# A change to a kernel

A Trainium2 kernel in raw Bass. Each change is traced through the code before it is run; then its result is given, and at the end why.

## The inputs

From the reference program:

~~~python
kernel_name = 'mk_adj_resnorm_d1_adj_r2_b98219'
_drawn_inputs = setup_inputs
def setup_inputs(seed: int=0):
    np.random.seed(seed)
    _w = jnp.asarray
    def _rec_inputs():
        import jax
        import jax.numpy as jnp
        _gk = jax.random.key(seed)
        x = -8.776e-05 + 1 * jax.random.normal(jax.random.fold_in(_gk, 1), (10000, 128), jnp.float32)
        _a = jax.random.bernoulli(jax.random.fold_in(_gk, 2), 0.0016, (10000, 10000))
        _a = jnp.logical_or(_a, jnp.eye(10000, dtype=bool))
        _af = _a.astype(jnp.float32)
        _af = _af * jax.random.uniform(jax.random.fold_in(_gk, 3), (10000, 10000), jnp.float32, 0.05, 1)
        adj = _af
        return (x, adj)
    x, adj = _rec_inputs()
    def _L0_gnn_setup():
        import jax, jax.numpy as jnp
        import numpy as np
        N_USER = 10000
        N_ITEM = 10000
        HID = 128
        key = jax.random.key(seed)
        k1, k2, k3, k4, k5, k6, k7 = jax.random.split(key, 7)
        scale = 1.0 / np.sqrt(HID)
        return {'user_feat': jax.random.normal(k1, (N_USER, HID), dtype=jnp.float32), 'item_feat': jax.random.normal(k2, (N_ITEM, HID), dtype=jnp.float32), 'adj': jax.random.uniform(k3, (N_USER, N_ITEM), dtype=jnp.float32), 'W_item': jax.random.uniform(k4, (HID, HID), dtype=jnp.float32, minval=-scale, maxval=scale), 'b_item': jax.random.uniform(k5, (HID,), dtype=jnp.float32, minval=-scale, maxval=scale), 'W_user': jax.random.uniform(k6, (HID, HID), dtype=jnp.float32, minval=-scale, maxval=scale), 'b_user': jax.random.uniform(k7, (HID,), dtype=jnp.float32, minval=-scale, maxval=scale)}
    _L0_gnn_all = _L0_gnn_setup()
    _L0_gnn_in = {k: v for k, v in _L0_gnn_all.items() if k in ('item_feat', 'W_item', 'b_item', 'W_user', 'b_user')}
    del _L0_gnn_all
    return {'x': x, 'adj': adj, 'L0_gnn_item_feat': _L0_gnn_in['item_feat'], 'L0_gnn_W_item': _L0_gnn_in['W_item'], 'L0_gnn_b_item': _L0_gnn_in['b_item'], 'L0_gnn_W_user': _L0_gnn_in['W_user'], 'L0_gnn_b_user': _L0_gnn_in['b_user']}
def setup_inputs(seed=0):
    import zlib
    import numpy as np
    out = dict(_drawn_inputs(seed))
    spreads = {}
    factors = {}
    for name, (base, spread) in spreads.items():
        noise = np.random.default_rng([zlib.crc32(name.encode()), seed]).standard_normal(out[name].shape)
        drawn = base * np.exp(spread * noise) if base else spread * noise
        out[name] = jnp.asarray(drawn.astype(out[name].dtype))
    for name, factor in factors.items():
        out[name] = (out[name] * factor).astype(out[name].dtype)
    return out
~~~

## The kernel

This version passes the check below.

~~~python
from contextlib import ExitStack
import concourse.bass as bass
from concourse import mybir
F32 = mybir.dt.float32
F32R = mybir.dt.float32r
ALU = mybir.AluOpType
ACT = mybir.ActivationFunctionType
P = 128
N_USER = 10000
N_ITEM = 10000
HID = 128
EPS = 1e-5
WIDE = 512
NARROW = N_USER % WIDE
GROUPS = N_USER // WIDE + 1
BLOCKS = 4
FULL = N_ITEM // P
TAIL = N_ITEM - FULL * P
CHUNKS = FULL + 2
PER_TILE = 4
TILES = CHUNKS // PER_TILE
LAST = TILES - 1
LAST_FULL = FULL - LAST * PER_TILE
AT_TAIL, AT_USER, AT_FULL = 0, 1, 2
STEPS = TILES + 1
ADJ_RING = 5
PART_RING = 4
ITEM_RING = 2
H_RING = 3
LOOP_PAIRS = (GROUPS - 4) // 2
RELU_AT = 4
ADD_X_AT = 5
TURN_AT = 7
STATS_AT, MOMENTS_AT = 8, 9
STD_AT = 11
RSTD_AT, SHIFT_AT = 12, 13
NORM_AT = 15
LOAD_X_AT = 10
STORE_AT = 2
def later(g, n):
    return not isinstance(g, int) or g >= n
def width(g):
    return NARROW if isinstance(g, int) and g == GROUPS - 1 else WIDE
def adj_count(g, t):
    return g * 16 * (TILES // ADJ_RING) + 16 * (t // ADJ_RING + 1)
def steps_to(g, t):
    if t < 0:
        return steps_to(g - 1, TILES + t)
    return g * STEPS + t + 1 + (1 if t == LAST else 0)
def item_chunks(t):
    return PER_TILE if t < LAST else LAST_FULL + 1
def chunk(t, c):
    if t < LAST:
        return t * PER_TILE + c
    return {AT_TAIL: FULL, AT_USER: FULL + 1}.get(c, t * PER_TILE + c - AT_FULL)
def gnn_kernel(nc, adj_t, adj_tail, x_t, adj_narrow, tail_narrow, x_narrow, item_t, w_item_t, b_item, w_user_t, b_user, out):
    with ExitStack() as ctx:
        def sb(name, shape, dt=F32):
            return ctx.enter_context(nc.sbuf_tensor(name, shape, dt))
        def psum(name, shape):
            return ctx.enter_context(nc.psum_tensor(name, shape, F32))
        def sem(name):
            return ctx.enter_context(nc.semaphore(name))
        adj = sb("adj", [P, ADJ_RING, PER_TILE, WIDE])
        adj_hi = sb("adj_hi", [P, PART_RING, PER_TILE, WIDE], F32R)
        adj_lo = sb("adj_lo", [P, PART_RING, PER_TILE, WIDE], F32R)
        xg = sb("xg", [P, WIDE])
        h_hi = sb("h_hi", [P, CHUNKS, HID], F32R)
        h_lo = sb("h_lo", [P, CHUNKS, HID], F32R)
        h_full = sb("h_full", [P, H_RING, PER_TILE, HID])
        items = sb("items", [P, ITEM_RING, PER_TILE * P])
        w_item = sb("w_item", [P, HID])
        w_user = sb("w_user", [P, HID])
        bias_item = sb("bias_item", [P, HID])
        bias_user = sb("bias_user", [P, 1])
        eps = sb("eps", [P, 1])
        ident = sb("ident", [P, P])
        relu_t = sb("relu_t", [P, WIDE])
        z_t = sb("z_t", [P, BLOCKS, P])
        stats = sb("stats", [P, BLOCKS, 6])
        moments = sb("moments", [P, BLOCKS, 2])
        std = sb("std", [P, BLOCKS])
        rstd = sb("rstd", [P, BLOCKS])
        shift = sb("shift", [P, BLOCKS])
        normed = sb("normed", [P, BLOCKS, HID])
        acc = [psum(f"acc{i}", [P, 512]) for i in range(2)]
        z_ps = psum("z_ps", [P, BLOCKS, HID])
        h_ps = [psum(f"h_ps{i}", [P, PER_TILE, HID]) for i in range(2)]
        adj_landed = [sem(f"adj_landed{i}") for i in range(ADJ_RING)]
        item_landed = [sem(f"item_landed{i}") for i in range(ITEM_RING)]
        tail_landed = sem("tail_landed")
        x_landed = sem("x_landed")
        weights_landed = sem("weights_landed")
        out_stored = sem("out_stored")
        ident_zeroed = sem("ident_zeroed")
        ident_ready = sem("ident_ready")
        pads_ready = sem("pads_ready")
        h_product = sem("h_product")
        tail_zeroed = sem("tail_zeroed")
        h_full_made = sem("h_full_made")
        w_hi_made = sem("w_hi_made")
        w_lo_made = sem("w_lo_made")
        h_hi_made = sem("h_hi_made")
        h_lo_made = sem("h_lo_made")
        hi_made = sem("hi_made")
        lo_made = sem("lo_made")
        tile_done = sem("tile_done")
        relu_done = sem("relu_done")
        z_added = sem("z_added")
        z_turned = sem("z_turned")
        stats_done = sem("stats_done")
        moments_done = sem("moments_done")
        std_done = sem("std_done")
        rstd_done = sem("rstd_done")
        shift_done = sem("shift_done")
        out_ready = sem("out_ready")
        block = ctx.enter_context(nc.Block())
        @block.sync
        def _(sp):
            def load_items(t):
                if t >= ITEM_RING:
                    sp.wait_ge(h_product, t - ITEM_RING + 1)
                n = min(PER_TILE * P, N_ITEM - t * PER_TILE * P)
                sp.dma_start(items[:, t % ITEM_RING, 0:n],
                             item_t[:, t * PER_TILE * P:t * PER_TILE * P + n]).then_inc(item_landed[t % ITEM_RING], 16)
            def load_adj(g, t):
                if later(g, 1) or t >= ADJ_RING:
                    sp.wait_ge(lo_made, steps_to(g, t - ADJ_RING))
                n = PER_TILE if t < LAST else LAST_FULL
                u = width(g)
                tail_rows = adj_tail[g] if u == WIDE else tail_narrow
                full_rows = adj_t[g] if u == WIDE else adj_narrow
                if t == LAST:
                    sp.dma_start(adj[0:TAIL, t % ADJ_RING, AT_TAIL, 0:u], tail_rows).then_inc(tail_landed, 16)
                sp.dma_start(adj[:, t % ADJ_RING, PER_TILE - n:PER_TILE, 0:u],
                             full_rows[:, t * PER_TILE:t * PER_TILE + n, :]).then_inc(adj_landed[t % ADJ_RING], 16)
            def load_x(g):
                if later(g, 1):
                    sp.wait_ge(z_added, g)
                u = width(g)
                sp.dma_start(xg[:, 0:u], x_t[g] if u == WIDE else x_narrow).then_inc(x_landed, 16)
            def store(g):
                sp.wait_ge(out_ready, g + 1)
                sp.dma_start(out[g], normed[:, :, :]).then_inc(out_stored, 16)
            def load_group(g):
                for t in range(TILES):
                    if t == STORE_AT and later(g, 2):
                        store(g - 2)
                    if t == LOAD_X_AT:
                        load_x(g)
                    load_adj(g, t)
            sp.dma_start(w_item[:, :], w_item_t).then_inc(weights_landed, 16)
            load_items(0)
            sp.dma_start(bias_item[:, :], b_item.rearrange("(a n) -> a n", a=1).to_broadcast([P, HID])).then_inc(weights_landed, 16)
            load_items(1)
            sp.dma_start(w_user[:, :], w_user_t).then_inc(weights_landed, 16)
            sp.dma_start(bias_user[:, :], b_user.rearrange("(p a) -> p a", a=1)).then_inc(weights_landed, 16)
            for t in range(TILES):
                if t >= ITEM_RING:
                    load_items(t)
                if t == LOAD_X_AT:
                    load_x(0)
                load_adj(0, t)
            load_group(1)
            with sp.Fori(1, LOOP_PAIRS + 1) as i:
                load_group(2 * i)
                load_group(2 * i + 1)
            load_group(GROUPS - 2)
            load_group(GROUPS - 1)
            store(GROUPS - 2)
            store(GROUPS - 1)
            sp.wait_ge(out_stored, 16 * GROUPS)
        @block.tensor
        def _(pe):
            def project_items(t):
                pe.wait_ge(item_landed[t % ITEM_RING], 16 * (t // ITEM_RING + 1))
                if t >= 2:
                    pe.wait_ge(h_full_made, t - 1)
                for c in range(item_chunks(t)):
                    m = min(P, N_ITEM - (t * PER_TILE + c) * P)
                    mm = nc.tensor.matmul(h_ps[t % 2][0:m, c, :], items[:, t % ITEM_RING, c * P:c * P + m],
                                          w_item[:, :], start=True, stop=True)
                mm.then_inc(h_product, 1)
            def tile_product(g, t, parity):
                s = t % PART_RING
                u = width(g)
                into = acc[parity][:, 0:u]
                parts = [(range(PER_TILE), steps_to(g, t))]
                if t == LAST:
                    parts = [(range(AT_FULL), steps_to(g, t) - 1), (range(AT_FULL, PER_TILE), steps_to(g, t))]
                for places, steps in parts:
                    pe.wait_ge(hi_made, steps)
                    for c in places:
                        k = chunk(t, c)
                        nc.tensor.matmul(into, h_hi[:, k, :], adj_hi[:, s, c, 0:u], start=(k == 0), stop=False)
                        nc.tensor.matmul(into, h_lo[:, k, :], adj_hi[:, s, c, 0:u], start=False, stop=False)
                    pe.wait_ge(lo_made, steps)
                    for c in places:
                        mm = nc.tensor.matmul(into, h_hi[:, chunk(t, c), :], adj_lo[:, s, c, 0:u],
                                              start=False, stop=(t == LAST and c == PER_TILE - 1))
                mm.then_inc(tile_done, 1)
            def turn_back(g):
                pe.wait_ge(z_added, g + 1)
                if later(g, 1):
                    pe.wait_ge(out_ready, g)
                for b in range(BLOCKS):
                    mm = nc.tensor.transpose(z_ps[:, b, :], z_t[:, b, :], ident[:, :])
                mm.then_inc(z_turned, 1)
            def group(g, parity):
                if later(g, 2):
                    pe.wait_ge(relu_done, g - 1)
                for t in range(TILES):
                    if t == TURN_AT:
                        turn_back(g - 1)
                    tile_product(g, t, parity)
            pe.wait_ge(weights_landed, 64)
            project_items(0)
            project_items(1)
            for t in range(TILES):
                if t + 2 < TILES:
                    project_items(t + 2)
                if t == LAST:
                    pe.wait_ge(w_lo_made, 1)
                pe.wait_ge(h_lo_made, t + 1)
                tile_product(0, t, 0)
            pe.wait_ge(ident_ready, 1)
            pe.wait_ge(pads_ready, 1)
            group(1, 1)
            with pe.Fori(1, LOOP_PAIRS + 1) as i:
                group(2 * i, 0)
                group(2 * i + 1, 1)
            group(GROUPS - 2, 0)
            group(GROUPS - 1, 1)
            turn_back(GROUPS - 1)
        @block.scalar
        def _(act):
            def split_hi(g, t):
                a, s = t % ADJ_RING, t % PART_RING
                u = width(g)
                start = 0
                if later(g, 1) or t >= PART_RING:
                    act.wait_ge(tile_done, g * TILES + t - PART_RING + 1)
                if t == LAST:
                    act.wait_ge(tail_landed, 16 * (g + 1))
                    nc.scalar.copy(adj_hi[:, s, AT_TAIL, 0:u], adj[:, a, AT_TAIL, 0:u])
                    act.wait_ge(x_landed, 16 * (g + 1))
                    nc.scalar.copy(adj_hi[:, s, AT_USER, 0:u], xg[:, 0:u]).then_inc(hi_made, 1)
                    start = AT_FULL
                act.wait_ge(adj_landed[a], adj_count(g, t))
                nc.scalar.copy(adj_hi[:, s, start:, 0:u], adj[:, a, start:, 0:u]).then_inc(hi_made, 1)
            def relu(g, parity):
                act.wait_ge(tile_done, (g + 1) * TILES)
                if later(g, 1):
                    act.wait_ge(z_added, g)
                u = width(g)
                nc.scalar.activation(relu_t[:, 0:u], acc[parity][:, 0:u], ACT.Relu,
                                     bias=bias_user[:, 0:1]).then_inc(relu_done, 1)
            def deviation(g):
                act.wait_ge(moments_done, g + 1)
                nc.scalar.activation(std[:, :], moments[:, :, 1], ACT.Sqrt, bias=eps[:, 0:1]).then_inc(std_done, 1)
            def normalise(g):
                act.wait_ge(shift_done, g + 1)
                if later(g, 1):
                    act.wait_ge(out_stored, 16 * g)
                for b in range(BLOCKS):
                    ins = nc.scalar.activation(normed[:, b, :], z_ps[:, b, :], ACT.Identity,
                                               bias=shift[:, b:b + 1], scale=rstd[:, b:b + 1])
                ins.then_inc(out_ready, 1)
            def group(g, parity):
                for t in range(TILES):
                    split_hi(g, t)
                    if t == RELU_AT:
                        relu(g - 1, 1 - parity)
                    if t == STD_AT:
                        deviation(g - 1)
                    if t == NORM_AT:
                        normalise(g - 1)
            act.wait_ge(weights_landed, 64)
            nc.scalar.copy(h_hi[:, CHUNKS - 1, :], w_user[:, :]).then_inc(w_hi_made, 1)
            act.wait_ge(pads_ready, 1)
            for t in range(TILES):
                split_hi(0, t)
                act.wait_ge(h_full_made, t + 1)
                n = item_chunks(t)
                nc.scalar.copy(h_hi[:, t * PER_TILE:t * PER_TILE + n, :],
                               h_full[:, t % H_RING, 0:n, :]).then_inc(h_hi_made, 1)
            group(1, 1)
            with act.Fori(1, LOOP_PAIRS + 1) as i:
                group(2 * i, 0)
                group(2 * i + 1, 1)
            group(GROUPS - 2, 0)
            group(GROUPS - 1, 1)
            relu(GROUPS - 1, 1)
            deviation(GROUPS - 1)
            normalise(GROUPS - 1)
        @block.gpsimd
        def _(pool):
            nc.gpsimd.memset(ident[:, :], 0.0).then_inc(ident_zeroed, 1)
            pool.wait_ge(ident_zeroed, 1)
            nc.gpsimd.affine_select(out=ident[:, :], in_=ident[:, :], compare_op=ALU.not_equal, fill=1.0,
                                    base=0, pattern=[[-1, P]], channel_multiplier=1).then_inc(ident_ready, 1)
            pool.wait_ge(w_hi_made, 1)
            nc.gpsimd.tensor_tensor(h_lo[:, CHUNKS - 1, :], w_user[:, :], h_hi[:, CHUNKS - 1, :].bitcast(F32),
                                    ALU.subtract).then_inc(w_lo_made, 1)
            for t in range(TILES):
                n = item_chunks(t)
                k = t * PER_TILE
                pool.wait_ge(h_hi_made, t + 1)
                nc.gpsimd.tensor_tensor(h_lo[:, k:k + n, :], h_full[:, t % H_RING, 0:n, :],
                                        h_hi[:, k:k + n, :].bitcast(F32), ALU.subtract).then_inc(h_lo_made, 1)
        @block.vector
        def _(dve):
            def add_item_bias(t):
                n = item_chunks(t)
                s = t % H_RING
                if t >= H_RING:
                    dve.wait_ge(h_lo_made, t - H_RING + 1)
                if t == LAST:
                    n -= 1
                    nc.vector.memset(h_full[:, s, n, :], 0.0).then_inc(tail_zeroed, 1)
                    dve.wait_ge(tail_zeroed, 1)
                dve.wait_ge(h_product, t + 1)
                ins = nc.vector.tensor_tensor(h_full[:, s, 0:n, :], h_ps[t % 2][:, 0:n, :],
                                              bias_item[:, None, :].to_broadcast([P, n, HID]), ALU.add)
                if t == LAST:
                    ins = nc.vector.tensor_tensor(h_full[0:TAIL, s, n, :], h_ps[t % 2][0:TAIL, n, :],
                                                  bias_item[0:TAIL, :], ALU.add)
                ins.then_inc(h_full_made, 1)
            def split_lo(g, t):
                a, s = t % ADJ_RING, t % PART_RING
                u = width(g)
                start = 0
                if t == LAST:
                    dve.wait_ge(hi_made, steps_to(g, t) - 1)
                    nc.vector.tensor_tensor(adj_lo[:, s, AT_TAIL, 0:u], adj[:, a, AT_TAIL, 0:u],
                                            adj_hi[:, s, AT_TAIL, 0:u].bitcast(F32), ALU.subtract)
                    nc.vector.tensor_tensor(adj_lo[:, s, AT_USER, 0:u], xg[:, 0:u],
                                            adj_hi[:, s, AT_USER, 0:u].bitcast(F32),
                                            ALU.subtract).then_inc(lo_made, 1)
                    start = AT_FULL
                dve.wait_ge(hi_made, steps_to(g, t))
                nc.vector.tensor_tensor(adj_lo[:, s, start:, 0:u], adj[:, a, start:, 0:u],
                                        adj_hi[:, s, start:, 0:u].bitcast(F32), ALU.subtract).then_inc(lo_made, 1)
            def add_x(g):
                dve.wait_ge(relu_done, g + 1)
                if later(g, 1):
                    dve.wait_ge(z_turned, g)
                u = width(g)
                nc.vector.tensor_tensor(z_t[:, :, 0:u // BLOCKS],
                                        relu_t[:, 0:u].rearrange("p (b n) -> p b n", b=BLOCKS),
                                        xg[:, 0:u].rearrange("p (b n) -> p b n", b=BLOCKS),
                                        ALU.add).then_inc(z_added, 1)
            def statistics(g):
                dve.wait_ge(z_turned, g + 1)
                for b in range(BLOCKS):
                    ins = nc.vector.bn_stats(stats[:, b, :], z_ps[:, b, :])
                ins.then_inc(stats_done, 1)
            def aggregate(g):
                if later(g, 1):
                    dve.wait_ge(out_ready, g)
                dve.wait_ge(stats_done, g + 1)
                dve.nop(nofuse=True)
                for b in range(BLOCKS):
                    ins = nc.vector.bn_aggr(moments[:, b, :], stats[:, b, :])
                ins.then_inc(moments_done, 1)
            def reciprocal(g):
                dve.wait_ge(std_done, g + 1)
                nc.vector.reciprocal(rstd[:, :], std[:, :]).then_inc(rstd_done, 1)
            def mean_shift(g):
                dve.wait_ge(rstd_done, g + 1)
                nc.vector.scalar_tensor_tensor(out=shift[:, :], in0=moments[:, :, 0], scalar=-1.0,
                                               in1=rstd[:, :], op0=ALU.mult, op1=ALU.mult).then_inc(shift_done, 1)
            def group(g):
                for t in range(TILES):
                    split_lo(g, t)
                    if t == ADD_X_AT:
                        add_x(g - 1)
                    if t == STATS_AT:
                        statistics(g - 1)
                    if t == MOMENTS_AT:
                        aggregate(g - 1)
                    if t == RSTD_AT:
                        reciprocal(g - 1)
                    if t == SHIFT_AT:
                        mean_shift(g - 1)
            nc.vector.memset(eps[:, :], EPS)
            nc.vector.memset(z_t[:, :, :], 0.0).then_inc(pads_ready, 1)
            dve.wait_ge(pads_ready, 1)
            dve.wait_ge(weights_landed, 64)
            add_item_bias(0)
            add_item_bias(1)
            for t in range(TILES):
                split_lo(0, t)
                if t + 2 < TILES:
                    add_item_bias(t + 2)
            group(1)
            with dve.Fori(1, LOOP_PAIRS + 1) as i:
                group(2 * i)
                group(2 * i + 1)
            group(GROUPS - 2)
            group(GROUPS - 1)
            add_x(GROUPS - 1)
            statistics(GROUPS - 1)
            aggregate(GROUPS - 1)
            reciprocal(GROUPS - 1)
            mean_shift(GROUPS - 1)
def kernel(x, adj, L0_gnn_item_feat, L0_gnn_W_item, L0_gnn_b_item, L0_gnn_W_user, L0_gnn_b_user):
    import numpy as np
    import concourse.bacc as bacc
    from concourse.bass_utils import run_bass_kernel_spmd
    full = FULL * P
    wide = N_USER - NARROW
    adj, x = np.asarray(adj), np.asarray(x)
    groups = adj[:wide].reshape(GROUPS - 1, WIDE, N_ITEM)
    arrays = {
        "adj_t": np.ascontiguousarray(groups[:, :, :full].reshape(GROUPS - 1, WIDE, FULL, P).transpose(0, 3, 2, 1)),
        "adj_tail": np.ascontiguousarray(groups[:, :, full:].transpose(0, 2, 1)),
        "x_t": np.ascontiguousarray(x[:wide].reshape(GROUPS - 1, WIDE, HID).transpose(0, 2, 1)),
        "adj_narrow": np.ascontiguousarray(adj[wide:, :full].reshape(NARROW, FULL, P).transpose(2, 1, 0)),
        "tail_narrow": np.ascontiguousarray(adj[wide:, full:].T),
        "x_narrow": np.ascontiguousarray(x[wide:].T),
        "item_t": np.ascontiguousarray(np.asarray(L0_gnn_item_feat).T),
        "w_item_t": np.ascontiguousarray(np.asarray(L0_gnn_W_item).T),
        "b_item": np.ascontiguousarray(L0_gnn_b_item),
        "w_user_t": np.ascontiguousarray(np.asarray(L0_gnn_W_user).T),
        "b_user": np.ascontiguousarray(L0_gnn_b_user),
    }
    nc = bacc.Bacc("TRN2", target_bir_lowering=False, num_devices=1)
    args = [nc.dram_tensor(n, v.shape, mybir.dt.from_np(v.dtype), kind="ExternalInput").ap() for n, v in arrays.items()]
    out = nc.dram_tensor("out", (GROUPS, P, BLOCKS, HID), F32, kind="ExternalOutput").ap()
    gnn_kernel(nc, *args, out)
    r = run_bass_kernel_spmd(nc, [arrays], core_ids=[0])
    got = r.results[0]["out"]
    return np.concatenate([got[:-1].transpose(0, 2, 1, 3).reshape(wide, HID),
                           got[-1, :NARROW // BLOCKS].transpose(1, 0, 2).reshape(NARROW, HID)])
~~~

## The check

Each version is built for the chip and then run in the instruction-level simulator with its race detector on. The run must end, and the outputs must be finite and agree with the reference within bounds. A version can fail by a data race, a semaphore race, a deadlock, NaN or inf, wrong values, a read of memory that it has not written, or a refusal by the build. The simulator fills memory that was never written with NaN and refuses most reads of bytes that still belong to an earlier tile. The race detector takes semaphore waits and drains, with what follows from them, as order. Queue order serves between TensorE's matmuls and transposes, except in the row-tile case below; on another engine it does not order a compute instruction's write after an earlier compute instruction's read, whatever the distance. It also counts as data races, when nothing orders them, two engines on one PSUM bank and 32-partition quadrant, reads included; two matmuls from different row tiles of one tiling mode into one bank and quadrant; and two Pool instructions in which different Q7 cores both read or both write the same 16 partitions, the cores being counted from each operand's start partition. A wait on an engine's compute instruction covers its earlier compute instructions. Most reads of SBUF or PSUM bytes last written under another tensor's name are refused, padding included.

## Change 1, to the kernel above

~~~diff
--- before.py
+++ after.py
@@ -13,21 +13,27 @@
 WIDE = 512
 NARROW = N_USER % WIDE
 GROUPS = N_USER // WIDE + 1
-BLOCKS = 4
+LOOP_PAIRS = (GROUPS - 4) // 2
+BLOCKS = WIDE // P
 FULL = N_ITEM // P
 TAIL = N_ITEM - FULL * P
-CHUNKS = FULL + 2
+USER = FULL
 PER_TILE = 4
-TILES = CHUNKS // PER_TILE
+TILES = (FULL + 2) // PER_TILE
 LAST = TILES - 1
 LAST_FULL = FULL - LAST * PER_TILE
-AT_TAIL, AT_USER, AT_FULL = 0, 1, 2
+AT_USER, AT_FULL = 1, 2
+PACK_HI, PACK_LO, PACK_HI_AGAIN = 0, 32, 64
+PACKS = (PACK_HI, PACK_LO, PACK_HI_AGAIN)
+HALVES = ((0, 2), (2, PER_TILE))
 STEPS = TILES + 1
 ADJ_RING = 5
 PART_RING = 4
-ITEM_RING = 2
-H_RING = 3
-LOOP_PAIRS = (GROUPS - 4) // 2
+ITEM_RING = 4
+H_RING = 4
+H_PS_RING = 4
+LEAD = 4
+WARM = 7
 RELU_AT = 4
 ADD_X_AT = 5
 TURN_AT = 7
@@ -41,19 +47,28 @@
     return not isinstance(g, int) or g >= n
 def width(g):
     return NARROW if isinstance(g, int) and g == GROUPS - 1 else WIDE
+def blocks(g):
+    return -(-width(g) // P)
 def adj_count(g, t):
     return g * 16 * (TILES // ADJ_RING) + 16 * (t // ADJ_RING + 1)
 def steps_to(g, t):
     if t < 0:
         return steps_to(g - 1, TILES + t)
-    return g * STEPS + t + 1 + (1 if t == LAST else 0)
-def item_chunks(t):
-    return PER_TILE if t < LAST else LAST_FULL + 1
+    return g * STEPS + t + 2 + (1 if t == LAST else 0)
+def full_chunks(t):
+    return PER_TILE if t < LAST else LAST_FULL
 def chunk(t, c):
     if t < LAST:
         return t * PER_TILE + c
-    return {AT_TAIL: FULL, AT_USER: FULL + 1}.get(c, t * PER_TILE + c - AT_FULL)
-def gnn_kernel(nc, adj_t, adj_tail, x_t, adj_narrow, tail_narrow, x_narrow, item_t, w_item_t, b_item, w_user_t, b_user, out):
+    return USER if c == AT_USER else t * PER_TILE + c - AT_FULL
+def parts(g, t):
+    steps = steps_to(g, t)
+    if t == LAST:
+        return [(range(AT_USER, AT_FULL), steps - 1), (range(AT_FULL, PER_TILE), steps)]
+    if t == 0 and not later(g, 1):
+        return [(range(*HALVES[0]), steps - 1), (range(*HALVES[1]), steps)]
+    return [(range(PER_TILE), steps)]
+def gnn_kernel(nc, adj_t, adj_tail, x_t, adj_narrow, tail_narrow, x_narrow, item_t, weights, out):
     with ExitStack() as ctx:
         def sb(name, shape, dt=F32):
             return ctx.enter_context(nc.sbuf_tensor(name, shape, dt))
@@ -64,44 +79,56 @@
         adj = sb("adj", [P, ADJ_RING, PER_TILE, WIDE])
         adj_hi = sb("adj_hi", [P, PART_RING, PER_TILE, WIDE], F32R)
         adj_lo = sb("adj_lo", [P, PART_RING, PER_TILE, WIDE], F32R)
+        tail_in = sb("tail_in", [P, WIDE])
+        tail_pack = sb("tail_pack", [P, WIDE], F32R)
         xg = sb("xg", [P, WIDE])
-        h_hi = sb("h_hi", [P, CHUNKS, HID], F32R)
-        h_lo = sb("h_lo", [P, CHUNKS, HID], F32R)
+        h_hi = sb("h_hi", [P, USER + 1, HID], F32R)
+        h_lo = sb("h_lo", [P, USER + 1, HID], F32R)
+        h_pack = sb("h_pack", [P, HID], F32R)
         h_full = sb("h_full", [P, H_RING, PER_TILE, HID])
         items = sb("items", [P, ITEM_RING, PER_TILE * P])
-        w_item = sb("w_item", [P, HID])
-        w_user = sb("w_user", [P, HID])
+        w_all = sb("w_all", [P, 2 * HID + 2])
         bias_item = sb("bias_item", [P, HID])
-        bias_user = sb("bias_user", [P, 1])
         eps = sb("eps", [P, 1])
         ident = sb("ident", [P, P])
-        relu_t = sb("relu_t", [P, WIDE])
-        z_t = sb("z_t", [P, BLOCKS, P])
         stats = sb("stats", [P, BLOCKS, 6])
         moments = sb("moments", [P, BLOCKS, 2])
         std = sb("std", [P, BLOCKS])
         rstd = sb("rstd", [P, BLOCKS])
         shift = sb("shift", [P, BLOCKS])
-        normed = sb("normed", [P, BLOCKS, HID])
+        items_tail = items[:, LAST % ITEM_RING, LAST_FULL * P:LAST_FULL * P + P]
+        z_t = items[:, 0, :]
+        normed = items[:, 1, :].rearrange("p (b n) -> p b n", b=BLOCKS)
+        w_item = w_all[:, 0:HID]
+        w_user = w_all[:, HID:2 * HID]
+        bias_user = w_all[:, 2 * HID:2 * HID + 1]
+        b_item = w_all[:, 2 * HID + 1:2 * HID + 2]
         acc = [psum(f"acc{i}", [P, 512]) for i in range(2)]
         z_ps = psum("z_ps", [P, BLOCKS, HID])
-        h_ps = [psum(f"h_ps{i}", [P, PER_TILE, HID]) for i in range(2)]
+        h_ps = [psum(f"h_ps{i}", [P, PER_TILE, HID]) for i in range(H_PS_RING)]
+        bias_ps = psum("bias_ps", [P, HID])
         adj_landed = [sem(f"adj_landed{i}") for i in range(ADJ_RING)]
+        half_landed = sem("half_landed")
         item_landed = [sem(f"item_landed{i}") for i in range(ITEM_RING)]
+        items_tail_landed = sem("items_tail_landed")
         tail_landed = sem("tail_landed")
         x_landed = sem("x_landed")
         weights_landed = sem("weights_landed")
         out_stored = sem("out_stored")
         ident_zeroed = sem("ident_zeroed")
         ident_ready = sem("ident_ready")
+        items_tail_zeroed = sem("items_tail_zeroed")
+        tail_in_zeroed = sem("tail_in_zeroed")
         pads_ready = sem("pads_ready")
+        bias_spread = sem("bias_spread")
+        bias_ready = sem("bias_ready")
         h_product = sem("h_product")
-        tail_zeroed = sem("tail_zeroed")
         h_full_made = sem("h_full_made")
         w_hi_made = sem("w_hi_made")
         w_lo_made = sem("w_lo_made")
         h_hi_made = sem("h_hi_made")
         h_lo_made = sem("h_lo_made")
+        h_pack_made = sem("h_pack_made")
         hi_made = sem("hi_made")
         lo_made = sem("lo_made")
         tile_done = sem("tile_done")
@@ -120,20 +147,30 @@
             def load_items(t):
                 if t >= ITEM_RING:
                     sp.wait_ge(h_product, t - ITEM_RING + 1)
-                n = min(PER_TILE * P, N_ITEM - t * PER_TILE * P)
+                n = full_chunks(t) * P
                 sp.dma_start(items[:, t % ITEM_RING, 0:n],
                              item_t[:, t * PER_TILE * P:t * PER_TILE * P + n]).then_inc(item_landed[t % ITEM_RING], 16)
+            def load_items_tail():
+                sp.wait_ge(items_tail_zeroed, 1)
+                for at in PACKS:
+                    sp.dma_start(items_tail[:, at:at + TAIL], item_t[:, FULL * P:N_ITEM]).then_inc(items_tail_landed, 16)
             def load_adj(g, t):
                 if later(g, 1) or t >= ADJ_RING:
                     sp.wait_ge(lo_made, steps_to(g, t - ADJ_RING))
-                n = PER_TILE if t < LAST else LAST_FULL
+                n = full_chunks(t)
                 u = width(g)
                 tail_rows = adj_tail[g] if u == WIDE else tail_narrow
                 full_rows = adj_t[g] if u == WIDE else adj_narrow
                 if t == LAST:
-                    sp.dma_start(adj[0:TAIL, t % ADJ_RING, AT_TAIL, 0:u], tail_rows).then_inc(tail_landed, 16)
+                    if not later(g, 1):
+                        sp.wait_ge(tail_in_zeroed, 1)
+                    for at in PACKS:
+                        sp.dma_start(tail_in[at:at + TAIL, 0:u], tail_rows).then_inc(tail_landed, 16)
                 sp.dma_start(adj[:, t % ADJ_RING, PER_TILE - n:PER_TILE, 0:u],
                              full_rows[:, t * PER_TILE:t * PER_TILE + n, :]).then_inc(adj_landed[t % ADJ_RING], 16)
+            def load_first_halves():
+                for (a, b), landed in zip(HALVES, (half_landed, adj_landed[0])):
+                    sp.dma_start(adj[:, 0, a:b, :], adj_t[0, :, a:b, :]).then_inc(landed, 16)
             def load_x(g):
                 if later(g, 1):
                     sp.wait_ge(z_added, g)
@@ -141,7 +178,8 @@
                 sp.dma_start(xg[:, 0:u], x_t[g] if u == WIDE else x_narrow).then_inc(x_landed, 16)
             def store(g):
                 sp.wait_ge(out_ready, g + 1)
-                sp.dma_start(out[g], normed[:, :, :]).then_inc(out_stored, 16)
+                n = blocks(g)
+                sp.dma_start(out[g, :, 0:n, :], normed[:, 0:n, :]).then_inc(out_stored, 16)
             def load_group(g):
                 for t in range(TILES):
                     if t == STORE_AT and later(g, 2):
@@ -149,15 +187,17 @@
                     if t == LOAD_X_AT:
                         load_x(g)
                     load_adj(g, t)
-            sp.dma_start(w_item[:, :], w_item_t).then_inc(weights_landed, 16)
-            load_items(0)
-            sp.dma_start(bias_item[:, :], b_item.rearrange("(a n) -> a n", a=1).to_broadcast([P, HID])).then_inc(weights_landed, 16)
-            load_items(1)
-            sp.dma_start(w_user[:, :], w_user_t).then_inc(weights_landed, 16)
-            sp.dma_start(bias_user[:, :], b_user.rearrange("(p a) -> p a", a=1)).then_inc(weights_landed, 16)
-            for t in range(TILES):
-                if t >= ITEM_RING:
-                    load_items(t)
+            for t in range(LEAD):
+                load_items(t)
+            load_first_halves()
+            load_items(LEAD)
+            load_adj(0, 1)
+            load_items(LEAD + 1)
+            for t in range(2, TILES):
+                if t + LEAD < TILES:
+                    load_items(t + LEAD)
+                if t + LEAD == LAST:
+                    load_items_tail()
                 if t == LOAD_X_AT:
                     load_x(0)
                 load_adj(0, t)
@@ -172,29 +212,40 @@
             sp.wait_ge(out_stored, 16 * GROUPS)
         @block.tensor
         def _(pe):
+            def warm_up():
+                pe.wait_ge(ident_ready, 1)
+                for b in range(WARM):
+                    nc.tensor.matmul(z_ps[:, b % BLOCKS, :], ident[:, :], ident[:, :], start=True, stop=True)
+            def spread_bias():
+                pe.wait_ge(weights_landed, 16)
+                nc.tensor.matmul(bias_ps[:, :], b_item.to_broadcast([P, P]), ident[:, :],
+                                 start=True, stop=True).then_inc(bias_spread, 1)
             def project_items(t):
                 pe.wait_ge(item_landed[t % ITEM_RING], 16 * (t // ITEM_RING + 1))
-                if t >= 2:
-                    pe.wait_ge(h_full_made, t - 1)
-                for c in range(item_chunks(t)):
-                    m = min(P, N_ITEM - (t * PER_TILE + c) * P)
-                    mm = nc.tensor.matmul(h_ps[t % 2][0:m, c, :], items[:, t % ITEM_RING, c * P:c * P + m],
-                                          w_item[:, :], start=True, stop=True)
+                if t >= H_PS_RING:
+                    pe.wait_ge(h_full_made, t - H_PS_RING + 1)
+                n = full_chunks(t)
+                for c in range(n):
+                    mm = nc.tensor.matmul(h_ps[t % H_PS_RING][:, c, :], items[:, t % ITEM_RING, c * P:c * P + P],
+                                          w_item, start=True, stop=True)
+                if t == LAST:
+                    pe.wait_ge(items_tail_landed, 16 * len(PACKS))
+                    mm = nc.tensor.matmul(h_ps[t % H_PS_RING][:, n, :], items_tail, w_item,
+                                          start=True, stop=True)
                 mm.then_inc(h_product, 1)
             def tile_product(g, t, parity):
                 s = t % PART_RING
                 u = width(g)
                 into = acc[parity][:, 0:u]
-                parts = [(range(PER_TILE), steps_to(g, t))]
-                if t == LAST:
-                    parts = [(range(AT_FULL), steps_to(g, t) - 1), (range(AT_FULL, PER_TILE), steps_to(g, t))]
-                for places, steps in parts:
+                for places, steps in parts(g, t):
                     pe.wait_ge(hi_made, steps)
                     for c in places:
                         k = chunk(t, c)
                         nc.tensor.matmul(into, h_hi[:, k, :], adj_hi[:, s, c, 0:u], start=(k == 0), stop=False)
                         nc.tensor.matmul(into, h_lo[:, k, :], adj_hi[:, s, c, 0:u], start=False, stop=False)
                     pe.wait_ge(lo_made, steps)
+                    if t == LAST and AT_USER in places:
+                        nc.tensor.matmul(into, h_pack[:, :], tail_pack[:, 0:u], start=False, stop=False)
                     for c in places:
                         mm = nc.tensor.matmul(into, h_hi[:, chunk(t, c), :], adj_lo[:, s, c, 0:u],
                                               start=False, stop=(t == LAST and c == PER_TILE - 1))
@@ -203,8 +254,8 @@
                 pe.wait_ge(z_added, g + 1)
                 if later(g, 1):
                     pe.wait_ge(out_ready, g)
-                for b in range(BLOCKS):
-                    mm = nc.tensor.transpose(z_ps[:, b, :], z_t[:, b, :], ident[:, :])
+                for b in range(blocks(g)):
+                    mm = nc.tensor.transpose(z_ps[:, b, :], z_t[:, b * P:b * P + P], ident[:, :])
                 mm.then_inc(z_turned, 1)
             def group(g, parity):
                 if later(g, 2):
@@ -213,17 +264,18 @@
                     if t == TURN_AT:
                         turn_back(g - 1)
                     tile_product(g, t, parity)
-            pe.wait_ge(weights_landed, 64)
-            project_items(0)
-            project_items(1)
+            warm_up()
+            spread_bias()
+            for t in range(LEAD):
+                project_items(t)
             for t in range(TILES):
-                if t + 2 < TILES:
-                    project_items(t + 2)
+                if t >= 1 and t + LEAD - 1 < TILES:
+                    project_items(t + LEAD - 1)
                 if t == LAST:
                     pe.wait_ge(w_lo_made, 1)
+                    pe.wait_ge(h_pack_made, 1)
                 pe.wait_ge(h_lo_made, t + 1)
                 tile_product(0, t, 0)
-            pe.wait_ge(ident_ready, 1)
             pe.wait_ge(pads_ready, 1)
             group(1, 1)
             with pe.Fori(1, LOOP_PAIRS + 1) as i:
@@ -241,20 +293,31 @@
                 if later(g, 1) or t >= PART_RING:
                     act.wait_ge(tile_done, g * TILES + t - PART_RING + 1)
                 if t == LAST:
-                    act.wait_ge(tail_landed, 16 * (g + 1))
-                    nc.scalar.copy(adj_hi[:, s, AT_TAIL, 0:u], adj[:, a, AT_TAIL, 0:u])
+                    act.wait_ge(tail_landed, 16 * len(PACKS) * (g + 1))
+                    nc.scalar.copy(tail_pack[:, 0:u], tail_in[:, 0:u])
                     act.wait_ge(x_landed, 16 * (g + 1))
                     nc.scalar.copy(adj_hi[:, s, AT_USER, 0:u], xg[:, 0:u]).then_inc(hi_made, 1)
                     start = AT_FULL
                 act.wait_ge(adj_landed[a], adj_count(g, t))
                 nc.scalar.copy(adj_hi[:, s, start:, 0:u], adj[:, a, start:, 0:u]).then_inc(hi_made, 1)
+            def split_hi_half(half):
+                a, b = HALVES[half]
+                act.wait_ge(adj_landed[0] if half else half_landed, 16)
+                nc.scalar.copy(adj_hi[:, 0, a:b, :], adj[:, 0, a:b, :]).then_inc(hi_made, 1)
+            def split_h(t):
+                n = full_chunks(t)
+                act.wait_ge(h_full_made, t + 1)
+                if t == LAST:
+                    nc.scalar.copy(h_pack[:, :], h_full[:, t % H_RING, n, :])
+                nc.scalar.copy(h_hi[:, t * PER_TILE:t * PER_TILE + n, :],
+                               h_full[:, t % H_RING, 0:n, :]).then_inc(h_hi_made, 1)
             def relu(g, parity):
                 act.wait_ge(tile_done, (g + 1) * TILES)
                 if later(g, 1):
-                    act.wait_ge(z_added, g)
-                u = width(g)
-                nc.scalar.activation(relu_t[:, 0:u], acc[parity][:, 0:u], ACT.Relu,
-                                     bias=bias_user[:, 0:1]).then_inc(relu_done, 1)
+                    act.wait_ge(z_turned, g)
+                u = width(g)
+                nc.scalar.activation(z_t[:, 0:u], acc[parity][:, 0:u], ACT.Relu,
+                                     bias=bias_user).then_inc(relu_done, 1)
             def deviation(g):
                 act.wait_ge(moments_done, g + 1)
                 nc.scalar.activation(std[:, :], moments[:, :, 1], ACT.Sqrt, bias=eps[:, 0:1]).then_inc(std_done, 1)
@@ -262,7 +325,7 @@
                 act.wait_ge(shift_done, g + 1)
                 if later(g, 1):
                     act.wait_ge(out_stored, 16 * g)
-                for b in range(BLOCKS):
+                for b in range(blocks(g)):
                     ins = nc.scalar.activation(normed[:, b, :], z_ps[:, b, :], ACT.Identity,
                                                bias=shift[:, b:b + 1], scale=rstd[:, b:b + 1])
                 ins.then_inc(out_ready, 1)
@@ -275,15 +338,19 @@
                         deviation(g - 1)
                     if t == NORM_AT:
                         normalise(g - 1)
-            act.wait_ge(weights_landed, 64)
-            nc.scalar.copy(h_hi[:, CHUNKS - 1, :], w_user[:, :]).then_inc(w_hi_made, 1)
+            act.dma_start(w_all[:, :], weights).then_inc(weights_landed, 16)
+            for t in range(LEAD - 1):
+                split_h(t)
+            split_hi_half(0)
+            split_hi_half(1)
+            for t in range(1, TILES):
+                if t + LEAD - 2 < TILES:
+                    split_h(t + LEAD - 2)
+                if t == LAST:
+                    act.wait_ge(weights_landed, 16)
+                    nc.scalar.copy(h_hi[:, USER, :], w_user).then_inc(w_hi_made, 1)
+                split_hi(0, t)
             act.wait_ge(pads_ready, 1)
-            for t in range(TILES):
-                split_hi(0, t)
-                act.wait_ge(h_full_made, t + 1)
-                n = item_chunks(t)
-                nc.scalar.copy(h_hi[:, t * PER_TILE:t * PER_TILE + n, :],
-                               h_full[:, t % H_RING, 0:n, :]).then_inc(h_hi_made, 1)
             group(1, 1)
             with act.Fori(1, LOOP_PAIRS + 1) as i:
                 group(2 * i, 0)
@@ -299,41 +366,43 @@
             pool.wait_ge(ident_zeroed, 1)
             nc.gpsimd.affine_select(out=ident[:, :], in_=ident[:, :], compare_op=ALU.not_equal, fill=1.0,
                                     base=0, pattern=[[-1, P]], channel_multiplier=1).then_inc(ident_ready, 1)
-            pool.wait_ge(w_hi_made, 1)
-            nc.gpsimd.tensor_tensor(h_lo[:, CHUNKS - 1, :], w_user[:, :], h_hi[:, CHUNKS - 1, :].bitcast(F32),
-                                    ALU.subtract).then_inc(w_lo_made, 1)
             for t in range(TILES):
-                n = item_chunks(t)
+                n = full_chunks(t)
                 k = t * PER_TILE
+                if t == LAST - LEAD:
+                    pool.wait_ge(h_product, LAST - ITEM_RING + 1)
+                    nc.gpsimd.memset(items_tail, 0.0).then_inc(items_tail_zeroed, 1)
                 pool.wait_ge(h_hi_made, t + 1)
                 nc.gpsimd.tensor_tensor(h_lo[:, k:k + n, :], h_full[:, t % H_RING, 0:n, :],
                                         h_hi[:, k:k + n, :].bitcast(F32), ALU.subtract).then_inc(h_lo_made, 1)
+            again = slice(PACK_HI_AGAIN, PACK_HI_AGAIN + TAIL)
+            pool.wait_ge(h_lo_made, TILES)
+            nc.gpsimd.tensor_tensor(h_pack[again, :], h_full[again, LAST % H_RING, LAST_FULL, :],
+                                    h_pack[again, :].bitcast(F32), ALU.subtract).then_inc(h_pack_made, 1)
+            pool.wait_ge(h_pack_made, 1)
+            pool.wait_ge(w_hi_made, 1)
+            nc.gpsimd.tensor_tensor(h_lo[:, USER, :], w_user, h_hi[:, USER, :].bitcast(F32),
+                                    ALU.subtract).then_inc(w_lo_made, 1)
         @block.vector
         def _(dve):
             def add_item_bias(t):
-                n = item_chunks(t)
+                n = full_chunks(t) + (1 if t == LAST else 0)
                 s = t % H_RING
                 if t >= H_RING:
                     dve.wait_ge(h_lo_made, t - H_RING + 1)
-                if t == LAST:
-                    n -= 1
-                    nc.vector.memset(h_full[:, s, n, :], 0.0).then_inc(tail_zeroed, 1)
-                    dve.wait_ge(tail_zeroed, 1)
                 dve.wait_ge(h_product, t + 1)
-                ins = nc.vector.tensor_tensor(h_full[:, s, 0:n, :], h_ps[t % 2][:, 0:n, :],
-                                              bias_item[:, None, :].to_broadcast([P, n, HID]), ALU.add)
-                if t == LAST:
-                    ins = nc.vector.tensor_tensor(h_full[0:TAIL, s, n, :], h_ps[t % 2][0:TAIL, n, :],
-                                                  bias_item[0:TAIL, :], ALU.add)
-                ins.then_inc(h_full_made, 1)
+                nc.vector.tensor_tensor(h_full[:, s, 0:n, :], h_ps[t % H_PS_RING][:, 0:n, :],
+                                        bias_item[:, None, :].to_broadcast([P, n, HID]),
+                                        ALU.add).then_inc(h_full_made, 1)
             def split_lo(g, t):
                 a, s = t % ADJ_RING, t % PART_RING
                 u = width(g)
                 start = 0
                 if t == LAST:
+                    low = slice(PACK_LO, PACK_LO + TAIL)
                     dve.wait_ge(hi_made, steps_to(g, t) - 1)
-                    nc.vector.tensor_tensor(adj_lo[:, s, AT_TAIL, 0:u], adj[:, a, AT_TAIL, 0:u],
-                                            adj_hi[:, s, AT_TAIL, 0:u].bitcast(F32), ALU.subtract)
+                    nc.vector.tensor_tensor(tail_pack[low, 0:u], tail_in[low, 0:u],
+                                            tail_pack[low, 0:u].bitcast(F32), ALU.subtract)
                     nc.vector.tensor_tensor(adj_lo[:, s, AT_USER, 0:u], xg[:, 0:u],
                                             adj_hi[:, s, AT_USER, 0:u].bitcast(F32),
                                             ALU.subtract).then_inc(lo_made, 1)
@@ -341,18 +410,18 @@
                 dve.wait_ge(hi_made, steps_to(g, t))
                 nc.vector.tensor_tensor(adj_lo[:, s, start:, 0:u], adj[:, a, start:, 0:u],
                                         adj_hi[:, s, start:, 0:u].bitcast(F32), ALU.subtract).then_inc(lo_made, 1)
+            def split_lo_half(half):
+                a, b = HALVES[half]
+                dve.wait_ge(hi_made, half + 1)
+                nc.vector.tensor_tensor(adj_lo[:, 0, a:b, :], adj[:, 0, a:b, :],
+                                        adj_hi[:, 0, a:b, :].bitcast(F32), ALU.subtract).then_inc(lo_made, 1)
             def add_x(g):
                 dve.wait_ge(relu_done, g + 1)
-                if later(g, 1):
-                    dve.wait_ge(z_turned, g)
-                u = width(g)
-                nc.vector.tensor_tensor(z_t[:, :, 0:u // BLOCKS],
-                                        relu_t[:, 0:u].rearrange("p (b n) -> p b n", b=BLOCKS),
-                                        xg[:, 0:u].rearrange("p (b n) -> p b n", b=BLOCKS),
-                                        ALU.add).then_inc(z_added, 1)
+                u = width(g)
+                nc.vector.tensor_tensor(z_t[:, 0:u], z_t[:, 0:u], xg[:, 0:u], ALU.add).then_inc(z_added, 1)
             def statistics(g):
                 dve.wait_ge(z_turned, g + 1)
-                for b in range(BLOCKS):
+                for b in range(blocks(g)):
                     ins = nc.vector.bn_stats(stats[:, b, :], z_ps[:, b, :])
                 ins.then_inc(stats_done, 1)
             def aggregate(g):
@@ -360,7 +429,7 @@
                     dve.wait_ge(out_ready, g)
                 dve.wait_ge(stats_done, g + 1)
                 dve.nop(nofuse=True)
-                for b in range(BLOCKS):
+                for b in range(blocks(g)):
                     ins = nc.vector.bn_aggr(moments[:, b, :], stats[:, b, :])
                 ins.then_inc(moments_done, 1)
             def reciprocal(g):
@@ -383,16 +452,19 @@
                         reciprocal(g - 1)
                     if t == SHIFT_AT:
                         mean_shift(g - 1)
-            nc.vector.memset(eps[:, :], EPS)
-            nc.vector.memset(z_t[:, :, :], 0.0).then_inc(pads_ready, 1)
-            dve.wait_ge(pads_ready, 1)
-            dve.wait_ge(weights_landed, 64)
-            add_item_bias(0)
-            add_item_bias(1)
-            for t in range(TILES):
+            nc.vector.memset(tail_in[:, :], 0.0).then_inc(tail_in_zeroed, 1)
+            nc.vector.memset(eps[:, :], EPS).then_inc(pads_ready, 1)
+            dve.wait_ge(bias_spread, 1)
+            nc.vector.tensor_copy(bias_item[:, :], bias_ps[:, :]).then_inc(bias_ready, 1)
+            dve.wait_ge(bias_ready, 1)
+            for t in range(LEAD):
+                add_item_bias(t)
+            split_lo_half(0)
+            split_lo_half(1)
+            for t in range(1, TILES):
+                if t + LEAD - 1 < TILES:
+                    add_item_bias(t + LEAD - 1)
                 split_lo(0, t)
-                if t + 2 < TILES:
-                    add_item_bias(t + 2)
             group(1)
             with dve.Fori(1, LOOP_PAIRS + 1) as i:
                 group(2 * i)
@@ -420,10 +492,8 @@
         "tail_narrow": np.ascontiguousarray(adj[wide:, full:].T),
         "x_narrow": np.ascontiguousarray(x[wide:].T),
         "item_t": np.ascontiguousarray(np.asarray(L0_gnn_item_feat).T),
-        "w_item_t": np.ascontiguousarray(np.asarray(L0_gnn_W_item).T),
-        "b_item": np.ascontiguousarray(L0_gnn_b_item),
-        "w_user_t": np.ascontiguousarray(np.asarray(L0_gnn_W_user).T),
-        "b_user": np.ascontiguousarray(L0_gnn_b_user),
+        "weights": np.concatenate([np.asarray(L0_gnn_W_item).T, np.asarray(L0_gnn_W_user).T,
+                                   np.asarray(L0_gnn_b_user)[:, None], np.asarray(L0_gnn_b_item)[:, None]], axis=1),
     }
     nc = bacc.Bacc("TRN2", target_bir_lowering=False, num_devices=1)
     args = [nc.dram_tensor(n, v.shape, mybir.dt.from_np(v.dtype), kind="ExternalInput").ap() for n, v in arrays.items()]
@@ -431,5 +501,4 @@
     gnn_kernel(nc, *args, out)
     r = run_bass_kernel_spmd(nc, [arrays], core_ids=[0])
     got = r.results[0]["out"]
-    return np.concatenate([got[:-1].transpose(0, 2, 1, 3).reshape(wide, HID),
-                           got[-1, :NARROW // BLOCKS].transpose(1, 0, 2).reshape(NARROW, HID)])
+    return got.transpose(0, 2, 1, 3).reshape(GROUPS * WIDE, HID)[:N_USER].copy()
~~~

### Trace

1. The hunks, in order.
 - Constants: FULL=78, TAIL=16, TILES=20, LAST=19, LAST_FULL=2, USER=78. ITEM_RING, H_RING, H_PS_RING and LEAD are all 4.
 - `blocks`, `steps_to` (one step more), `full_chunks`, `chunk`, `parts`.
 - Buffers: new `tail_in`, `tail_pack`, `h_pack`, `w_all`; `z_t` and `normed` become views of `items` slots 0 and 1; `h_ps` has four banks; new `bias_ps`; new semaphores.
 - SP: items tail, three tail DMAs, halves for tile 0, partial store, new prologue.
 - PE: warm-up, `spread_bias`, packed tail matmul, new lead.
 - ACT: weights DMA, halves, `split_h`, relu into `z_t`.
 - Pool: `items_tail` memset, `h_pack` low part, w low part moved last.
 - DVE: bias copy, halves, in-place `add_x`, `blocks(g)`.
 - Host: one `weights` array, output reshape.

2. Space, in bytes per partition. `adj` 40960, `adj_hi` and `adj_lo` 65536, `tail_in`+`tail_pack`+`xg` 6144, `h_hi`+`h_lo` 2·79·512=80896, `h_pack` 512, `h_full` 8192, `items` 8192, `w_all` 1032, `bias_item`+`ident` 1024, `eps` 4, stats and the small ones 176. Sum 212668. The Trainium skill's SBUF page gives about 208 KiB usable, or about 212,800 bytes. That leaves under 200 bytes; rounding each tensor to 32 bytes adds 100. It fits, narrowly; any further reservation by the builder is not visible. PSUM: 2+1+4 banks plus `bias_ps` is at most 8 banks.

3. Step counts. Group 0 increments `hi_made` twice for tile 0, so tile 0 ends at 2 = `steps_to(0,0)`; tile 18 at 20; LAST at 21 and 22 = 19+2+1. Group 1 tile 0 is 23 = 21+2. `load_adj(1,0)` waits `steps_to(0,15)`=17, the count after tile 15. `parts(0,0)` gives steps 1 and 2, matching the halves. `adj_landed[0]` gets 16 from the second half, matching `adj_count(0,0)`.

4. Can the prologue lock up? PE at trip t projects t+3, which needs `h_full_made`≥t and an items load that waits `h_product`≥t; both come from earlier trips. DVE at trip t adds t+3 (`h_lo_made`≥t, so Pool index t-1, from `split_h(t-1)`), then needs `split_hi(0,t)`. ACT at trip t runs `split_h(t+2)`, needing `h_full_made`≥t+3, which DVE reached at trip t-1. First trip: DVE's add(4) needs project(4), behind `tile_product(0,0)`, whose lo steps were issued before add(4). SP at t=15 waits `items_tail_zeroed`: Pool index 15 waits `h_product`≥16, reached in PE trip 12, which needs adj only to tile 12. LAST: PE waits `w_lo_made` and `h_pack_made`; ACT makes w high before `split_hi(0,19)`, and `split_h(19)` ran in trip 17. No cycle remains.

5. Items tail. Pool zeroes slot 3, columns 256:384, after `h_product`≥16, so project(15) has finished reading the slot. `load_items(19)` writes only columns 0:256. Three DMAs put 16 columns at 256, 288 and 320; PE waits all 48 counts. Every column is zero or data, so `h_ps[3][:,2,:]` is written on all 128 partitions.

6. Is the packed arithmetic complete? `h_pack` rows 0–15 and 32–47 are high; rows 64–79 become `h_full` minus high, which is low. `tail_pack` rows are high, low, high. The products are hi·hi + hi·lo + lo·hi. The remaining rows of `h_pack` hold rounded bias, not zero; the matching `tail_in` rows are zeroed once and never overwritten. The sum is right and has no NaN.

7. `tail_in` and `tail_pack` reuse. The next DMA into `tail_in` waits `lo_made` for (g,14), after DVE's group g-1 LAST, which itself waited for ACT's copy. ACT rewrites `tail_pack` after `tile_done`≥20g+16, past all of group g-1. DVE's low write waits `hi_made`, whose carrying copy follows the `tail_pack` copy on ACT; PE uses it after `lo_made` at the user step. Ordered.

8. Pool cores. `h_pack[again]` starts at partition 64, so cores count from there while neighbours start at 0. `pool.wait_ge(h_lo_made, TILES)` stands before it and `pool.wait_ge(h_pack_made, 1)` after it. Those two waits close the mismatch on both sides.

9. `z_t` over items slot 0. Last item user is project(16); relu(0) waits `tile_done`≥20, later on PE. Between groups relu(g) waits `z_turned`≥g, so the transpose of g-1 and its `add_x` are finished. DVE's in-place `add_x` waits relu. `normed` over slot 1 is written after `shift_done`, which follows a PE transpose later than project(17); later writes wait `out_stored`. The memory is under the single name `items`.

10. Removed `z_added` wait in relu and `z_turned` wait in `add_x`: is `z_t` still safe in `add_x(g)`? `relu_done` ≥ g+1 implies ACT's `z_turned`≥g. Closed transitively. `load_x` still waits `z_added`, so `xg` is protected.

11. Narrow group: u=272, `blocks`=3. The transpose reads `z_t` columns 0:384; 272:384 are finite leftovers of group 18, and affect only rows past user 10000, since each user is its own partition in `z_ps`. Block 3 of `moments` is stale but written. `out[19,:,3,:]` is never stored; host order is g, block, partition, and `[:N_USER]` cuts at row 272 of group 19, before block 3. The returned array has no unwritten element.

12. Bias. `b_item.to_broadcast([P, P])` as stationary gives out[m,n]=b[n] against `ident`. DVE copies `bias_ps` after `bias_spread` and waits `bias_ready` before use. The fp32 operands are legal, the output is 512 bytes in one bank. ACT's bias pointer `bias_user` follows ACT's own `weights_landed` wait; Pool's `w_user` read follows `w_hi_made`.

13. Warm-up writes `z_ps` from PE only; the first other reader comes after `turn_back(0)`. `h_ps` slots: project(t) waits `h_full_made`≥t-3, so DVE has left that bank. `h_full` slots wait `h_lo_made`, which follows ACT's read. `tail_in[low]` and `tail_pack[low]` both start at 32, the same quadrant, so the Trainium skill's VectorE page raises no hang over differing input quadrants.

14. `eps`: `pads_ready` is waited by ACT before group 1. The host's `np.concatenate` of transposed arrays may give a column-major array; the printed lines do not show how the runner copies it, so no fault follows.

15. Forecast: no race, cycle or unwritten read was found. The riskiest access is `z_t` inside `items`, closed by `act.wait_ge(tile_done, (g + 1) * TILES)` and `act.wait_ge(z_turned, g)`. The remaining doubt is the narrow space margin, then the unstored output block. A pass is expected.

Verdict before the run: it passes the check (chance of passing: 82 in 100).

### Result

The version passed the check.

## Why change 1 passed

A near version failed with a semaphore race:

~~~text
SemaphoreRace: Activation (I-2638) waits for semaphore $100 adj_landed0 >= 16, which can be met by SP (I-56) (incremented it to 16) and also by SP (I-57) (incremented it to 32): on hardware the wait may pass after either.
~~~

From that version to this one:

~~~diff
--- before.py
+++ after.py
@@ -51,6 +51,5 @@
     return -(-width(g) // P)
 def adj_count(g, t):
-    first = 1 if t % ADJ_RING == 0 else 0
-    return 16 * (g * (TILES // ADJ_RING) + t // ADJ_RING + 1 + first)
+    return g * 16 * (TILES // ADJ_RING) + 16 * (t // ADJ_RING + 1)
 def steps_to(g, t):
     if t < 0:
@@ -110,4 +109,5 @@
         bias_ps = psum("bias_ps", [P, HID])
         adj_landed = [sem(f"adj_landed{i}") for i in range(ADJ_RING)]
+        half_landed = sem("half_landed")
         item_landed = [sem(f"item_landed{i}") for i in range(ITEM_RING)]
         items_tail_landed = sem("items_tail_landed")
@@ -169,7 +169,7 @@
                 sp.dma_start(adj[:, t % ADJ_RING, PER_TILE - n:PER_TILE, 0:u],
                              full_rows[:, t * PER_TILE:t * PER_TILE + n, :]).then_inc(adj_landed[t % ADJ_RING], 16)
-            def load_first_half(half):
-                a, b = HALVES[half]
-                sp.dma_start(adj[:, 0, a:b, :], adj_t[0, :, a:b, :]).then_inc(adj_landed[0], 16)
+            def load_first_halves():
+                for (a, b), landed in zip(HALVES, (half_landed, adj_landed[0])):
+                    sp.dma_start(adj[:, 0, a:b, :], adj_t[0, :, a:b, :]).then_inc(landed, 16)
             def load_x(g):
                 if later(g, 1):
@@ -190,6 +190,5 @@
             for t in range(LEAD):
                 load_items(t)
-            load_first_half(0)
-            load_first_half(1)
+            load_first_halves()
             load_items(LEAD)
             load_adj(0, 1)
@@ -304,5 +303,5 @@
             def split_hi_half(half):
                 a, b = HALVES[half]
-                act.wait_ge(adj_landed[0], 16 * (half + 1))
+                act.wait_ge(adj_landed[0] if half else half_landed, 16)
                 nc.scalar.copy(adj_hi[:, 0, a:b, :], adj[:, 0, a:b, :]).then_inc(hi_made, 1)
             def split_h(t):
~~~

The easiest place to break was the split of tile 0 into two DMAs that are in flight together. In the near version, `load_first_half` sent both halves to `adj_landed[0]`, and `split_hi_half` waited `16 * (half + 1)`. The message says the wait for `adj_landed0 >= 16` on Activation can be met by SP (I-56) or by SP (I-57), both increments of that semaphore; the pair is named.

The deciding rule is on the Trainium skill's DMA page and agrees with the message. A DMA's 16 counts come from engines that finish independently, so with two DMAs in flight together on one semaphore a value of 16 may mix counts from both. The page reports stale data on trn2 from such sharing. The copy could then have read part of `adj[:, 0, 0:2, :]` before it landed; that outcome was not run.

In the passing version `half_landed` receives only the first half and `adj_landed[0]` only the second. `adj_landed[0] if half else half_landed` with 16 has one way to be met. The next DMA on `adj_landed[0]`, `load_adj(0, 5)`, waits for `lo_made` at 2, after both halves were consumed. `adj_count` therefore needs no extra first count. The three DMAs on `tail_landed` or `items_tail_landed` are safe because the waits ask for all 48 counts per use.

The trace in hindsight. The forecast was right. Step 3 came nearest to the deciding place, but it only matched totals: "`adj_landed[0]` gets 16 from the second half". It did not ask whether two DMAs in flight could share a count, so the reason for `half_landed` was left out.

Step 4 has a false figure: "needs adj only to tile 12". Project(15) stands before `tile_product(0, 12, 0)` in trip 12, so tile 11 is the last one needed; the absence of a cycle still holds.

The space sum of 212668 bytes and the step counts recount correctly. The pass settles the doubts in steps 2, 11 and 14 about space, the unstored block and the array order for the build and simulator, not for a chip.

To carry over. When one load is split into two DMAs in flight together and each part is waited for separately, check that each part has its own semaphore; matching totals does not show which DMA supplied the counts.
